# A change to a kernel

A Trainium2 kernel in raw Bass. Each change is traced through the code before it is run; then its result is given, and at the end why.

## The inputs

From the reference program:

~~~python
kernel_name = 'mk_adj_preln_d1_adj_r2_325dd4'
~~~

The reference program's inputs, by name, type and shape:

~~~text
x: float32 [128, 120, 512]
adj: float32 [120, 120]
L0_gnn_W1: float32 [512, 128]
L0_gnn_b1: float32 [128]
L0_gnn_W2: float32 [128, 512]
L0_gnn_b2: float32 [512]
L0_gnn_g_w: float32 [128, 120]
L0_gnn_g_b: float32 [128]
L0_gnn_th_w: float32 [128, 120]
L0_gnn_th_b: float32 [128]
L0_gnn_ph_w: float32 [128, 120]
L0_gnn_ph_b: float32 [128]
L0_gnn_wo_w: float32 [120, 128]
L0_gnn_wo_b: float32 [120]
L0_gnn_bn_gamma: float32 [120]
L0_gnn_bn_beta: float32 [120]
L0_gnn_bn_mean: float32 [120]
L0_gnn_bn_var: float32 [120]
~~~

## The kernel

This version passes the check below. Parts that the changes do not touch are left out, as marked.

~~~python
from contextlib import ExitStack
import numpy as np
import concourse.bass as bass
from concourse import mybir
from concourse.alu_op_type import AluOpType as ALU
F32, F32R = mybir.dt.float32, mybir.dt.float32r
ACT = mybir.ActivationFunctionType
AX = mybir.AxisListType.X
P = 128
N, D, HID, BATCH = 120, 512, 128, 128
N1 = N + 1
DC = D // P
HALF = D // 2
STEPS = N - 2
LEAF = 15
ROT = LEAF - 1
SWEEPS = 48
KS = 8
ROUNDS = 8
EPS = 2.0 ** -24
LN_EPS = 1e-5
BN_EPS = 1e-5
def shape_constants():
    p = np.arange(P)[:, None]
    n = np.arange(N)[None, :]
    parts = {
        "ident": p == np.arange(P)[None, :],
        "ones": np.ones((P, P)),
        "shift": p + 1 == n,
        "below": p > n,
        "unit": np.broadcast_to(np.arange(2 * N)[None, :] == N, (P, 2 * N)),
        "last": np.broadcast_to(p == N - 1, (P, P)),
        "index": np.broadcast_to(n, (P, N)),
        "row": p,
        "frac": np.broadcast_to(np.arange(1, KS + 1)[None, :], (P, KS)),
        "spread": p * KS + np.arange(1, KS + 1)[None, :],
        "tiny": np.full((P, 1), 1e-30),
    }
    at, col, arrays = {}, 0, []
    for name, v in parts.items():
        at[name] = (col, col + v.shape[1])
        col += v.shape[1]
        arrays.append(v.astype(np.float32))
    return np.ascontiguousarray(np.concatenate(arrays, 1)), at
class Chain:
    def __init__(self, engine, sem):
        self.engine, self.sem, self.n = engine, sem, 0
    def mark(self, ins):
        self.n += 1
        ins.then_inc(self.sem, 1)
    def wait(self, back=0):
        if self.n > back:
            self.engine.wait_ge(self.sem, self.n - back)
    def link(self, ins):
        self.mark(ins)
        self.wait()
    def reset(self):
        self.wait()
        self.engine.sem_clear(self.sem)
        self.n = 0
def gnn_block(nc, x, adj, W1, b1, W2, b2, g_w, g_b, th_w, th_b, ph_w, ph_b, wo_w, wo_b,
              bn_gamma, bn_beta, bn_mean, bn_var, consts, out, dbg=None):
    _, at = shape_constants()
    with ExitStack() as ctx:
        def sb(name, *shape):
            return ctx.enter_context(nc.sbuf_tensor(name, list(shape), F32))
        def sbr(name, *shape):
            return ctx.enter_context(nc.sbuf_tensor(name, list(shape), F32R))
        def sem(name):
            return ctx.enter_context(nc.semaphore(name))
        bank = [ctx.enter_context(nc.psum_tensor(f"bank{i}", [P, 512], F32)) for i in range(8)]
        C = sb("C", P, consts.shape[1])
        def const(name):
            return C[:, at[name][0]:at[name][1]]
        ident, ones, shift, below = (const(k) for k in ("ident", "ones", "shift", "below"))
        unit, last, index, row_no, frac, spread, tiny = (
            const(k) for k in ("unit", "last", "index", "row", "frac", "spread", "tiny"))
        w1_sb = sb("w1_sb", P, DC, HID)
        w2_sb = sb("w2_sb", P, D)
        b2_row = sb("b2_row", 1, D)
        b2_all = sb("b2_all", P, D)
        b1_col = sb("b1_col", P, 1)
        gwb = sb("gwb", P, N1)
        thb = sb("thb", P, N1)
        phb = sb("phb", P, N1)
        wo_sb = sb("wo_sb", P, HID)
        bn = sb("bn", P, 8)
        bnw = sb("bnw", P, 8)
        woS = sb("woS", P, HID)
        uiT = sb("uiT", P, N)
        id1 = sb("id1", P, N1)
        woU = sb("woU", P, N)
        A0 = sb("A0", P, N)
        col = sb("col", P, 16)
        L1 = sb("L1", P, N)
        L2 = sb("L2", P, N)
        LQ = sb("LQ", P, 2 * N)
        M = sb("M", P, N + 2 + 2 * N)
        XC, EC, MI = slice(0, 1), slice(1, 2), slice(2, N + 2)
        MA, MQ = slice(N + 2, 2 * N + 2), slice(2 * N + 2, 3 * N + 2)
        r1 = sb("r1", 1, 2 * N)
        pq = sb("pq", 1, 2 * N)
        vrow = sb("vrow", 1, N)
        nvrow = sb("nvrow", 1, N)
        junk = sb("junk", 1, N)
        sc = sb("sc", 1, 16)
        T = sb("T", P, 2 * N + 1)
        TD = sb("TD", P, 2 * N)
        QT = sb("QT", P, N)
        LT = sb("LT", P, 2 * LEAF + 1)
        lv = sb("lv", P, 4)
        lf = sb("lf", 1, 512)
        bi = sb("bi", P, 32)
        nE2 = sb("nE2", P, N)
        nEb = sb("nEb", P, N)
        sg = sb("sg", P, KS)
        Qs = sb("Qs", P, N, KS)
        rq = sb("rq", P, 2, KS)
        cnt = sb("cnt", P, KS)
        ev = sb("ev", P, 8, N + 2)
        sgn = sb("sgn", P, 128)
        Yt = sb("Yt", P, N)
        U = sb("U", P, N)
        xin = sb("xin", P, 2, D)
        st = sb("st", P, 2, 8)
        scr = sb("scr", P, D)
        rl = sb("rl", P, 2, D)
        rlT = sb("rlT", P, 2, DC, N)
        Y = sb("Y", P, BATCH * HID)
        yb = sb("yb", P, 2, HID)
        xres = sb("xres", P, 2, D)
        hT = sb("hT", P, 2, N)
        hTH = sbr("hTH", P, 2, N)
        hTL = sbr("hTL", P, 2, N)
        outA = sb("outA", P, D)
        outH = sbr("outH", P, 2, D)
        outL = sbr("outL", P, 2, D)
        psiH = sbr("psiH", P, 2, HALF)
        psiL = sbr("psiL", P, 2, HALF)
        w2H = sbr("w2H", P, D)
        w2L = sbr("w2L", P, D)
        fw = sb("fw", P, 3, HID)
        fwH = sbr("fwH", P, 3, HID)
        fwL = sbr("fwL", P, 3, HID)
        phP = sb("phP", P, 2, HALF)
        gP = sb("gP", P, 2, HALF)
        nmax = sb("nmax", P, 2, DC)
        ssum = sb("ssum", P, 2, DC)
        rsum = sb("rsum", P, 2, DC)
        pr = sb("pr", P, DC, HALF)
        prn = sb("prn", P, DC, HALF)
        prH = sbr("prH", P, 2, D)
        prL = sbr("prL", P, 2, D)
        gTH = sbr("gTH", P, 2, 2, N)
        gTL = sbr("gTL", P, 2, 2, N)
        res = sb("res", P, 2, D)
        s_w = sem("weights_loaded")
        s_v = sem("vector_step")
        s_setup = sem("setup_on_act")
        s_setp = sem("setup_on_pe")
        s_setv = sem("setup_on_dve")
        s_upd = sem("matrix_updated")
        s_x = sem("x_and_matrix_copied")
        s_e = sem("e_and_q_copied")
        s_xx = sem("x_squared")
        s_xd = sem("x_dots")
        s_px = sem("x_products")
        s_pe = sem("e_products")
        s_pq = sem("q_products")
        s_sq = sem("norm_ready")
        s_r1 = sem("pivot_row_copied")
        s_uv = sem("u_and_v_ready")
        s_lw = sem("leaf_square_ready")
        s_lr = sem("leaf_root_ready")
        s_tb = sem("tridiagonal_spread")
        s_ind = sem("shifts_compared")
        s_cs = sem("shifts_counted")
        s_xl = [sem("x_loaded_0"), sem("x_loaded_1")]
        s_ysum = sem("row_sum_ready")
        s_ymean = sem("row_mean_ready")
        s_yrelu = sem("relu_ready")
        s_ysq = sem("square_sum_ready")
# ... lines 183 to 211 left out
        s_exp = sem("exp_ready")
        s_rs = sem("reciprocal_ready")
        s_pn = sem("probs_normalised")
        s_ptmm = sem("probs_transposed")
        s_pt = sem("probs_upper_ready")
        s_ptl = sem("probs_lower_ready")
        s_fa = sem("out_in_final_sum")
        s_fin = sem("final_product")
        s_res = sem("result_ready")
        s_xr = [sem("residual_loaded_0"), sem("residual_loaded_1")]
        s_st = [sem("stored_0"), sem("stored_1")]
        s_dbg = sem("dbg")
        WEIGHTS = 18
        POOL0 = 4
        QC = slice(P, P + N)
        block = ctx.enter_context(nc.Block())
        def column(v, n):
            return v.rearrange("(n o) -> n o", o=1)
        @block.sync
        def _(sp):
            sp.dma_start(C[:, :], consts).then_inc(s_w, 16)
            sp.dma_start(A0[0:N, :], adj).then_inc(s_w, 16)
            for i, v in enumerate((bn_gamma, bn_beta, bn_mean, bn_var, wo_b)):
                sp.dma_start(bn[0:N, i:i + 1], column(v, N)).then_inc(s_w, 16)
            sp.dma_start(b1_col[:, :], column(b1, HID)).then_inc(s_w, 16)
            for t, w, b in ((gwb, g_w, g_b), (thb, th_w, th_b), (phb, ph_w, ph_b)):
                sp.dma_start(t[:, 0:N], w).then_inc(s_w, 16)
                sp.dma_start(t[:, N:N1], column(b, HID)).then_inc(s_w, 16)
            sp.dma_start(wo_sb[0:N, :], wo_w).then_inc(s_w, 16)
            sp.dma_start(w1_sb[:, :, :], W1.rearrange("(c p) h -> p c h", p=P)).then_inc(s_w, 16)
            sp.dma_start(w2_sb[:, :], W2).then_inc(s_w, 16)
            sp.dma_start(b2_row[:, :], b2.rearrange("(o d) -> o d", o=1)).then_inc(s_w, 16)
            def load_ln(b, par, free):
                if free:
                    sp.wait_ge(s_yrelu, b - 1)
                    sp.wait_ge(s_ysq, b - 1)
                sp.dma_start(xin[0:N, par, :], x[bass.ds(b, 1), :, :].rearrange("o n d -> (o n) d")).then_inc(s_xl[par], 16)
            load_ln(0, 0, False)
            load_ln(1, 1, False)
            with sp.Fori(1, BATCH // 2) as t:
                for par in range(2):
                    load_ln(2 * t + par, par, True)
            def load_res(b, par, free):
                if free:
                    sp.wait_ge(s_res, b - 1)
                sp.dma_start(xres[0:N, par, :], x[bass.ds(b, 1), :, :].rearrange("o n d -> (o n) d")).then_inc(s_xr[par], 16)
            def store(b, par):
                sp.wait_ge(s_res, b + 1)
                sp.dma_start(out[bass.ds(b, 1), :, :].rearrange("o n d -> (o n) d"), res[0:N, par, :]).then_inc(s_st[par], 16)
            load_res(0, 0, False)
            load_res(1, 1, False)
            with sp.Fori(1, BATCH // 2) as t:
                for par in range(2):
                    store(2 * t + par - 2, par)
                    load_res(2 * t + par, par, True)
            for par in range(2):
                store(BATCH - 2 + par, par)
            for par in range(2):
                sp.wait_ge(s_st[par], 16 * (BATCH // 2))
            if dbg is not None:
                sp.dma_start(dbg[:, 0:N], U[:, :]).then_inc(s_dbg, 16)
                sp.dma_start(dbg[:, N:3 * N + 1], T[:, :]).then_inc(s_dbg, 16)
                sp.wait_ge(s_dbg, 32)
        @block.vector
        def _(dve):
            ch = Chain(dve, s_v)
            TS, TT, STT = dve.tensor_scalar, dve.tensor_tensor, dve.scalar_tensor_tensor
            def dot(acc, a, b, op0=ALU.mult, op1=ALU.add, init=0.0):
                n = a.shape[-1]
                return dve.tensor_tensor_reduce(junk[0:1, 0:n], a, b, 1.0, init, op0, op1, acc)
            def absolute(to, a):
                return STT(out=to, in0=a, scalar=-1.0, in1=a, op0=ALU.mult, op1=ALU.max)
            def upper(to, a):
                return dve.tensor_copy(to, a)
            def lower(to, a, up):
                return TT(to, a, up.bitcast(F32), ALU.subtract)
            ch.mark(dve.memset(outA[:, :], 1.0))
            ch.mark(dve.memset(fw[:, :, :], 0.0))
            ch.mark(dve.memset(T[:, :], 0.0))
            ch.mark(dve.memset(U[:, :], 0.0))
            dve.wait_ge(s_w, 16 * WEIGHTS)
            A = A0[0:N, :]
            ch.mark(dve.tensor_copy(M[0:N, MI], ident[0:N, 0:N]))
            ch.mark(dve.tensor_reduce(col[0:N, 0:1], A, AX, ALU.add))
            ch.link(TT(L1[0:N, :], A, ident[0:N, 0:N], ALU.mult))
            ch.link(dve.tensor_reduce(col[0:N, 1:2], L1[0:N, :], AX, ALU.add))
            ch.link(TT(col[0:N, 2:3], col[0:N, 0:1], col[0:N, 1:2], ALU.subtract))
            dve.wait_ge(s_setp, 1)
            TT(col[0:N, 3:4], bank[0][0:N, 0:1], col[0:N, 2:3], ALU.add).then_inc(s_setv, 1)
            dve.wait_ge(s_setup, 1)
            ch.link(dve.reciprocal(col[0:N, 5:6], col[0:N, 4:5]))
            ch.link(TT(col[0:N, 6:7], col[0:N, 5:6], col[0:N, 5:6], ALU.mult))
            ch.link(TS(col[0:N, 6:7], col[0:N, 6:7], col[0:N, 3:4], -0.5, ALU.mult, ALU.mult))
            ch.link(TS(col[0:N, 7:8], col[0:N, 6:7], 1.5, col[0:N, 5:6], ALU.add, ALU.mult))
            TS(L2[0:N, :], ident[0:N, 0:N], col[0:N, 7:8], None, ALU.mult).then_inc(s_setv, 1)
            ch.link(STT(out=L1[0:N, :], in0=ident[0:N, 0:N], scalar=col[0:N, 3:4], in1=A,
                        op0=ALU.mult, op1=ALU.subtract))
            dve.wait_ge(s_setp, 2)
            STT(out=LQ[0:N, 0:N], in0=L1[0:N, :], scalar=col[0:N, 7:8], in1=bank[0][0:N, 0:N],
                op0=ALU.mult, op1=ALU.mult).then_inc(s_setv, 1)
            dve.wait_ge(s_setv, 3)
            dve.wait_ge(s_setp, 3)
            ch.link(TT(LQ[0:N, 0:N], bank[1][0:N, 0:N], LQ[0:N, 0:N], ALU.add))
            ch.link(TS(LQ[0:N, 0:N], LQ[0:N, 0:N], 0.5, None, ALU.mult))
            dve.tensor_copy(LQ[0:N, N:2 * N], ident[0:N, 0:N]).then_inc(s_setv, 1)
            tri, triQ, R, R2, RS, RD = bank[2], bank[0], bank[3], bank[4], bank[5], bank[6]
            ch.reset()
            with dve.Fori(0, STEPS // 2) as t:
                for k in (2 * t, 2 * t + 1):
                    col_k = tri[0:N, bass.ds(dve.snap(k), 1)]
                    below_k = C[0:N, bass.ds(dve.snap(k + at["below"][0]), 1)]
                    unit_k = C[0:1, bass.ds(dve.snap(k * -1 + (N - 1 + at["unit"][0])), N)]
                    dve.wait_ge(s_upd, k + 1)
                    TT(M[0:N, XC], col_k, below_k, ALU.mult).then_inc(s_x, 1)
                    dve.tensor_copy(M[0:N, MA], tri[0:N, 0:N]).then_inc(s_x, 1)
                    dve.wait_ge(s_xd, k + 1)
                    ch.mark(TS(sc[:, 0:1], RD[0:1, 0:1], 1e-30, None, ALU.max))
                    ch.mark(TS(sc[:, 2:3], RD[0:1, 1:2], 0.0, 0.5, ALU.is_ge, ALU.subtract))
                    ch.wait()
                    dve.wait_ge(s_sq, k + 1)
                    ch.link(dve.reciprocal(sc[:, 4:5], sc[:, 3:4]))
                    ch.link(STT(out=sc[:, 5:6], in0=sc[:, 4:5], scalar=sc[:, 0:1], in1=sc[:, 3:4],
                                op0=ALU.mult, op1=ALU.add))
                    ch.link(TT(sc[:, 6:7], sc[:, 5:6], sc[:, 2:3], ALU.mult))
                    ch.mark(STT(out=sc[:, 7:8], in0=RD[0:1, 1:2], scalar=2.0, in1=sc[:, 6:7],
                                op0=ALU.mult, op1=ALU.add))
                    dve.wait_ge(s_px, k + 1)
                    ch.mark(STT(out=vrow[:, :], in0=unit_k,
                                scalar=sc[:, 6:7], in1=R[0:1, 0:N], op0=ALU.mult, op1=ALU.add))
                    ch.wait(back=1)
                    ch.mark(STT(out=sc[:, 8:9], in0=sc[:, 7:8], scalar=sc[:, 6:7], in1=sc[:, 0:1],
                                op0=ALU.mult, op1=ALU.add))
                    dve.wait_ge(s_r1, k + 1)
                    ch.mark(STT(out=pq[:, 0:N], in0=r1[:, 0:N], scalar=sc[:, 6:7],
                                in1=R[0:1, N:2 * N], op0=ALU.mult, op1=ALU.add))
                    ch.wait(back=1)
                    ch.mark(dve.reciprocal(sc[:, 9:10], sc[:, 8:9]))
                    ch.wait(back=1)
                    ch.mark(dot(sc[:, 10:11], pq[:, 0:N], vrow[:, :]))
                    dve.wait_ge(s_pq, k + 1)
                    ch.mark(STT(out=pq[:, N:2 * N], in0=r1[:, N:2 * N], scalar=sc[:, 6:7],
                                in1=RS[0:1, QC], op0=ALU.mult, op1=ALU.add))
                    ch.wait(back=1)
                    ch.mark(STT(out=sc[:, 11:12], in0=sc[:, 10:11], scalar=-1.0, in1=sc[:, 9:10],
                                op0=ALU.mult, op1=ALU.mult))
                    TS(nvrow[:, :], vrow[:, :], sc[:, 9:10], -2.0, ALU.mult, ALU.mult).then_inc(s_uv, 1)
                    ch.wait()
                    STT(out=pq[:, 0:N], in0=vrow[:, :], scalar=sc[:, 11:12], in1=pq[:, 0:N],
                        op0=ALU.mult, op1=ALU.add).then_inc(s_uv, 1)
                ch.reset()
            dve.wait_ge(s_upd, STEPS + 1)
            ch.mark(TT(TD[0:N, 0:N], tri[0:N, 0:N], ident[0:N, 0:N], ALU.mult))
            ch.mark(TT(TD[0:N, N:2 * N], tri[0:N, 0:N], shift[0:N, :], ALU.mult))
            dve.tensor_copy(QT[0:N, :], triQ[0:N, 0:N]).then_inc(s_setv, 1)
            dve.wait_ge(s_tb, 1)
            ch.link(dve.tensor_copy(T[:, 0:2 * N], bank[3][:, 0:2 * N]))
            a, e = T[:, 0:N], T[:, N:2 * N]
            lo, w, wk, t0, t1 = (bi[:, i:i + 1] for i in range(5))
            lam, half = bi[:, 5:6], bi[:, 6:7]
            def bisect(n, a, e, an, first_round=False):
                h = (n + 1) // 2
                rad, tmp, Q = ev[:, 0, 0:n], ev[:, 1, 0:n], Qs[:, 0:n, :]
                ch.mark(absolute(rad, e))
                ch.mark(absolute(tmp, an))
                ch.mark(TT(nE2[:, 0:n], e, e, ALU.mult))
# ... lines 377 to 522 left out
            def dot2(to, acc, a, b, init=0.0):
                return dve.tensor_tensor_reduce(to, a, b, 1.0, init, ALU.mult, ALU.add, acc)
# ... lines 525 to 722 left out
            dve.wait_ge(s_setp, 6)
            ch.mark(TT(uiT[0:N, :], bank[2][0:N, N:2 * N], ident[0:N, 0:N], ALU.add))
            ch.mark(dve.tensor_copy(U[0:N, :], bank[2][0:N, 0:N]))
            gam_, beta_, mean_, var_, wob_ = (bn[0:N, i:i + 1] for i in range(5))
# ... lines 727 to 735 left out
            ch.link(TT(sc_, sc_, gam_, ALU.mult))
            ch.mark(dve.tensor_copy(id1[0:N, 0:N], ident[0:N, 0:N]))
            ch.mark(TS(id1[0:N, N:N1], t8, sc_, beta_, ALU.mult, ALU.add))
            TS(woS[0:N, :], wo_sb[0:N, :], sc_, None, ALU.mult).then_inc(s_setv, 1)
# ... lines 740 to 753 left out
            def keep_out(b, par):
                dve.wait_ge(s_omm, b + 1)
                if not isinstance(b, int) or b >= 1:
                    dve.wait_ge(s_ol, b)
                TT(outA[0:N, :], bank[1][0:N, :], b2_all[0:N, :], ALU.add).then_inc(s_o, 1)
                if not isinstance(b, int) or b >= 2:
                    dve.wait_ge(s_fa, b - 1)
                dve.wait_ge(s_o, b + 1)
                upper(outH[0:N1, par, :], outA[0:N1, :]).then_inc(s_oh, 1)
            def lower_h(b, par):
                dve.wait_ge(s_h, b + 1)
                lower(hTL[:, par, :], hT[:, par, :], hTH[:, par, :]).then_inc(s_hl, 1)
            def lower_psi_g(b, par):
                dve.wait_ge(s_ps, b + 1)
                lower(psiL[0:N1, par, :], bank[2][0:N1, 0:HALF], psiH[0:N1, par, :]).then_inc(s_psl, 1)
                dve.wait_ge(s_gt, b + 1)
                lower(gTL[:, par, :, :], bank[3][:, 0:2 * N].rearrange("p (m n) -> p m n", m=2),
                      gTH[:, par, :, :]).then_inc(s_gtl, 1)
            def pool_phi(b, par):
                dve.wait_ge(s_phmm, b + 1)
                if not isinstance(b, int) or b >= 2:
                    dve.wait_ge(s_gtmm, b - 1)
                dve.tensor_reduce(phP[:, par, :], bank[2][:, :].rearrange("p (m t) -> p m t", t=2),
                                  AX, ALU.max).then_inc(s_ph, 1)
            def pool_g(b, par):
                dve.wait_ge(s_gmm, b + 1)
                dve.tensor_reduce(gP[:, par, :], bank[3][:, :].rearrange("p (m t) -> p m t", t=2),
                                  AX, ALU.max).then_inc(s_g, 1)
            def scores_max(b, par):
                dve.wait_ge(s_fmm, b + 1)
                for h in range(2):
                    dve.tensor_reduce(nmax[:, par, 2 * h:2 * h + 2],
                                      bank[4 + h][:, :].rearrange("p (c m) -> p c m", c=2),
                                      AX, ALU.max, negate=True).then_inc(s_mx, 1)
            def sums(b, par):
                dve.wait_ge(s_exp, DC * (b + 1))
                dve.reciprocal(rsum[:, par, :], ssum[:, par, :]).then_inc(s_rs, 1)
            def lower_probs(b, par):
                for m in range(2):
                    dve.wait_ge(s_pt, 2 * b + m + 1)
                    lower(prL[:, m, :], bank[6 + m][:, :], prH[:, m, :]).then_inc(s_ptl, 1)
            def residual(b, par):
                dve.wait_ge(s_fin, b + 1)
                dve.wait_ge(s_xr[par], 8 * (b + 2 - par))
                if not isinstance(b, int) or b >= 2:
                    dve.wait_ge(s_st[par], 8 * (b - par))
                TT(res[0:N, par, :], bank[0][0:N, :], xres[0:N, par, :], ALU.add).then_inc(s_res, 1)
            def turn(b, par, more=True):
                pool_phi(b, par)
                if not isinstance(b, int) or b >= 1:
                    sums(b - 1, 1 - par)
                pool_g(b, par)
                if more:
                    lower_h(b + 1, 1 - par)
                lower_psi_g(b, par)
                if more:
                    keep_out(b + 1, 1 - par)
                if not isinstance(b, int) or b >= 1:
                    lower_probs(b - 1, 1 - par)
                scores_max(b, par)
                if not isinstance(b, int) or b >= 1:
                    residual(b - 1, 1 - par)
            lower_h(0, 0)
            keep_out(0, 0)
            turn(0, 0)
            with dve.Fori(0, BATCH // 2 - 1) as t:
                for par in range(2):
                    turn(2 * t + par + 1, 1 - par)
            turn(BATCH - 1, 1, more=False)
            sums(BATCH - 1, 1)
            lower_probs(BATCH - 1, 1)
            residual(BATCH - 1, 1)
        @block.scalar
        def _(act):
            act.wait_ge(s_setv, 1)
            act.activation(col[0:N, 4:5], col[0:N, 3:4], ACT.Sqrt).then_inc(s_setup, 1)
            tri, triQ, R, R2, RS, RD = bank[2], bank[0], bank[3], bank[4], bank[5], bank[6]
            def row_sum(b, par):
                act.wait_ge(s_xl[par], 8 * (b + 2 - par))
                if not isinstance(b, int) or b >= 1:
                    act.wait_ge(s_ysq, b)
                act.activation(scr[0:N, :], xin[0:N, par, :], ACT.Copy,
                               accum_out=st[0:N, par, 0:1]).then_inc(s_ysum, 1)
            def relu_squares(b, par):
                act.wait_ge(s_ymean, b + 1)
                if not isinstance(b, int) or b >= 2:
                    act.wait_ge(s_ytr, b - 1)
                act.activation(rl[0:N, par, :], xin[0:N, par, :], ACT.Relu,
                               bias=st[0:N, par, 1:2]).then_inc(s_yrelu, 1)
                act.wait_ge(s_ysum, b + 1)
                if not isinstance(b, int) or b >= 2:
                    act.wait_ge(s_pool, b + POOL0 - 1)
                act.activation(scr[0:N, :], xin[0:N, par, :], ACT.Square, bias=st[0:N, par, 1:2],
                               accum_out=st[0:N, par, 2:3]).then_inc(s_ysq, 1)
            def keep_relu_t(b, par):
                act.wait_ge(s_ytr, b + 1)
                if not isinstance(b, int) or b >= 2:
                    act.wait_ge(s_ymm, b - 1)
                act.activation(rlT[:, par, :, :], bank[7][:, 0:DC * N].rearrange("p (c n) -> p c n", c=DC),
                               ACT.Copy).then_inc(s_yev, 1)
            def keep_first(b, par):
                act.wait_ge(s_ymm, b + 1)
                act.wait_ge(s_yrstd, b + 1)
                act.activation(Y[0:N, bass.ds(b * HID, HID)], bank[1][0:N, 0:HID], ACT.Copy,
                               scale=st[0:N, par, 5:6]).then_inc(s_act, 1)
            def ln_turn(k, par):
                if not isinstance(k, int) or k >= 0:
                    keep_first(k, par)
                if not isinstance(k, int) or k + 3 < BATCH:
                    row_sum(k + 3, 1 - par)
                if not isinstance(k, int) or -2 <= k < BATCH - 2:
                    keep_relu_t(k + 2, par)
                if not isinstance(k, int) or k + 3 < BATCH:
                    relu_squares(k + 3, 1 - par)
            ln_turn(-3, 1)
            ln_turn(-2, 0)
            ln_turn(-1, 1)
            with act.Fori(0, STEPS // 2) as t:
                for par in range(2):
                    k = 2 * t + par
                    act.wait_ge(s_upd, k + 1)
                    act.activation(M[0:N, EC], C[0:N, bass.ds(k + 1, 1)], ACT.Copy).then_inc(s_e, 1)
                    act.activation(M[0:N, MQ], triQ[0:N, 0:N], ACT.Copy).then_inc(s_e, 1)
                    act.wait_ge(s_xx, k + 1)
                    act.activation(sc[:, 3:4], RS[0:1, 0:1], ACT.Sqrt, bias=tiny[0:1]).then_inc(s_sq, 1)
                    act.wait_ge(s_pe, k + 1)
                    act.activation(r1[:, :], R2[0:1, 0:2 * N], ACT.Copy).then_inc(s_r1, 1)
                    ln_turn(k, par)
            for k in range(STEPS, BATCH):
                ln_turn(k, k % 2)
            def leaf_root(s):
                act.wait_ge(s_lw, s + 1)
                act.activation(lf[:, 418:419], lf[:, 417:418], ACT.Sqrt, bias=tiny[0:1]).then_inc(s_lr, 1)
            with act.Fori(0, SWEEPS) as s:
                leaf_root(s)
            act.wait_ge(s_setv, 8)
            act.activation(bi[:, 7:8], bi[:, 3:4], ACT.Sqrt).then_inc(s_setup, 1)
            act.wait_ge(s_setv, 11)
            act.activation(bnw[0:N, 1:2], bnw[0:N, 0:1], ACT.Sqrt).then_inc(s_setup, 1)
            def stage1(b, par):
                act.wait_ge(s_hmm, b + 1)
                if not isinstance(b, int) or b >= 2:
                    act.wait_ge(s_omm, b - 1)
                act.activation(hTH[:, par, :], bank[1][:, 0:N], ACT.Relu, bias=b1_col[:, :])
                act.activation(hT[:, par, :], bank[1][:, 0:N], ACT.Relu, bias=b1_col[:, :]).then_inc(s_h, 1)
            def stage1b(b, par):
                act.wait_ge(s_psmm, b + 1)
                if not isinstance(b, int) or b >= 2:
                    act.wait_ge(s_fmm, b - 1)
                act.activation(psiH[0:N1, par, :], bank[2][0:N1, 0:HALF], ACT.Copy).then_inc(s_ps, 1)
                act.wait_ge(s_gtmm, b + 1)
                if not isinstance(b, int) or b >= 2:
                    act.wait_ge(s_fin, b - 1)
                act.activation(gTH[:, par, :, :], bank[3][:, 0:2 * N].rearrange("p (m n) -> p m n", m=2),
                               ACT.Copy).then_inc(s_gt, 1)
            def softmax(b, par):
                if not isinstance(b, int) or b >= 1:
                    act.wait_ge(s_pn, 2 * b)
                    act.wait_ge(s_rs, b)
                for c in range(DC):
                    if c % 2 == 0:
                        act.wait_ge(s_mx, 2 * b + c // 2 + 1)
                    act.activation(pr[:, c, :], bank[4 + c // 2][:, HALF * (c % 2):HALF * (c % 2 + 1)],
                                   ACT.Exp, bias=nmax[:, par, c:c + 1],
                                   accum_out=ssum[:, par, c:c + 1]).then_inc(s_exp, 1)
            def stage2(b, par):
                if not isinstance(b, int) or b >= 1:
                    act.wait_ge(s_fin, b)
                for m in range(2):
                    act.wait_ge(s_ptmm, 2 * b + m + 1)
                    act.activation(prH[:, m, :], bank[6 + m][:, :], ACT.Copy).then_inc(s_pt, 1)
            def turn(b, par, more=True):
                if more:
                    stage1(b + 1, 1 - par)
                stage1b(b, par)
                if not isinstance(b, int) or b >= 1:
                    stage2(b - 1, 1 - par)
                softmax(b, par)
            act.wait_ge(s_fold, 1)
            stage1(0, 0)
            turn(0, 0)
            with act.Fori(0, BATCH // 2 - 1) as t:
                for par in range(2):
                    turn(2 * t + par + 1, 1 - par)
            turn(BATCH - 1, 1, more=False)
            stage2(BATCH - 1, 1)
        @block.gpsimd
        def _(pool):
            pool.memset(bi[:, 8:9], -0.5).then_inc(s_pool, 1)
            pool.memset(bi[:, 9:10], -1.0 / D).then_inc(s_pool, 1)
            pool.memset(bi[:, 10:11], D * LN_EPS).then_inc(s_pool, 1)
            pool.wait_ge(s_w, 16 * WEIGHTS)
            pool.tensor_scalar(w1_sb[:, :, :], w1_sb[:, :, :], float(D) ** 0.5, 1.0, ALU.mult,
                               ALU.mult).then_inc(s_pool, 1)
            pool.wait_ge(s_pool, POOL0)
            def ln(b, par):
                pool.wait_ge(s_ysum, b + 1)
                if not isinstance(b, int) or b >= 2:
                    pool.wait_ge(s_ysq, b - 1)
                pool.tensor_tensor(st[0:N, par, 1:2], st[0:N, par, 0:1], bi[0:N, 9:10],
                                   ALU.mult).then_inc(s_ymean, 1)
                pool.wait_ge(s_ysq, b + 1)
                pool.tensor_tensor(st[0:N, par, 3:4], st[0:N, par, 2:3], bi[0:N, 10:11],
                                   ALU.add).then_inc(s_pool, 1)
                pool.wait_ge(s_pool, b + POOL0 + 1)
                if not isinstance(b, int) or b >= 2:
# ... lines 960 to 963 left out
            ln(1, 1)
            with pool.Fori(1, BATCH // 2) as t:
                for par in range(2):
                    ln(2 * t + par, par)
            def normalise(b, par):
                pool.wait_ge(s_rs, b + 1)
                if not isinstance(b, int) or b >= 1:
                    pool.wait_ge(s_ptmm, 2 * b)
                for c in range(0, DC, DC // 2):
                    half_ = slice(c, c + DC // 2)
                    pool.tensor_tensor(prn[:, half_, :], pr[:, half_, :],
                                       rsum[:, par, half_].unsqueeze(2).broadcast_to([P, DC // 2, HALF]),
                                       ALU.mult).then_inc(s_pn, 1)
            def fetch(b, par):
                pool.wait_ge(s_act, b + 1)
                if not isinstance(b, int) or b >= 2:
                    pool.wait_ge(s_hmm, b - 1)
                pool.tensor_copy(yb[0:N, par, :], Y[0:N, bass.ds(b * HID, HID)]).then_inc(s_yb, 1)
            def lower_out(b, par):
                pool.wait_ge(s_oh, b + 1)
                pool.tensor_tensor(outL[0:N1, par, :], outA[0:N1, :], outH[0:N1, par, :].bitcast(F32),
                                   ALU.subtract).then_inc(s_ol, 1)
            fetch(0, 0)
            lower_out(0, 0)
            fetch(1, 1)
            fetch(2, 0)
            lower_out(1, 1)
            normalise(0, 0)
            with pool.Fori(0, BATCH // 2 - 2) as t:
                for par in range(2):
                    fetch(2 * t + par + 3, 1 - par)
                    lower_out(2 * t + par + 2, par)
                    normalise(2 * t + par + 1, 1 - par)
            fetch(BATCH - 1, 1)
            for b in (BATCH - 2, BATCH - 1):
                lower_out(b, b % 2)
                normalise(b - 1, (b - 1) % 2)
            normalise(BATCH - 1, 1)
        @block.tensor
        def _(pe):
            mm = pe.matmul
            tri, triQ, R, R2, RS, RD = bank[2], bank[0], bank[3], bank[4], bank[5], bank[6]
            pe.wait_ge(s_w, 16 * WEIGHTS)
            mm(bank[0][0:N, 0:1], A0[0:N, :], ones[0:N, 0:1], start=True, stop=True).then_inc(s_setp, 1)
            pe.wait_ge(s_setv, 2)
            mm(bank[0][0:N, 0:N], ones[0:N, 0:N], L2[0:N, :], start=True, stop=True).then_inc(s_setp, 1)
            pe.wait_ge(s_setv, 3)
            pe.transpose(bank[1][0:N, 0:N], LQ[0:N, 0:N], ident[0:N, 0:N]).then_inc(s_setp, 1)
            pe.wait_ge(s_setv, 4)
            mm(tri[0:N, 0:N], ident[0:N, 0:N], LQ[0:N, 0:N], start=True, stop=True,
               skip_group_check=True)
            mm(triQ[0:N, 0:N], ident[0:N, 0:N], LQ[0:N, N:2 * N], start=True, stop=True,
               skip_group_check=True).then_inc(s_upd, 1)
            def transposes(b, par):
                pe.wait_ge(s_yrelu, b + 1)
                if not isinstance(b, int) or b >= 1:
                    pe.wait_ge(s_yev, b)
                for c in range(DC):
                    last_ = pe.transpose(bank[7][:, c * N:(c + 1) * N], rl[0:N, par, c * P:(c + 1) * P],
                                         ident[0:N, 0:N])
                last_.then_inc(s_ytr, 1)
            def first_begin(b, par):
                pe.wait_ge(s_yev, b + 1)
                if not isinstance(b, int) or b >= 1:
                    pe.wait_ge(s_act, b)
                for c in range(DC // 2):
                    mm(bank[1][0:N, 0:HID], rlT[:, par, c, :], w1_sb[:, c, :], start=c == 0, stop=False,
                       skip_group_check=True)
            def first_end(b, par):
                for c in range(DC // 2, DC):
                    last_ = mm(bank[1][0:N, 0:HID], rlT[:, par, c, :], w1_sb[:, c, :], start=False,
                               stop=c == DC - 1, skip_group_check=True)
                last_.then_inc(s_ymm, 1)
            transposes(0, 0)
            transposes(1, 1)
            pe.wait_ge(s_pool, POOL0)
            first_begin(0, 0)
            first_end(0, 0)
            with pe.Fori(0, STEPS // 2) as t:
                for par in range(2):
                    k = 2 * t + par
                    pe.wait_ge(s_x, 2 * k + 1)
                    pe.wait_ge(s_e, 2 * k + 1)
                    mm(RS[0:1, 0:1], M[0:N, XC], M[0:N, XC], start=True, stop=True).then_inc(s_xx, 1)
                    mm(RD[0:1, 0:2], M[0:N, XC], M[0:N, 0:2], start=True, stop=True).then_inc(s_xd, 1)
                    pe.wait_ge(s_x, 2 * k + 2)
                    mm(R[0:1, 0:2 * N], M[0:N, XC], M[0:N, 2:2 * N + 2], start=True, stop=True,
                       skip_group_check=True).then_inc(s_px, 1)
                    pe.wait_ge(s_e, 2 * k + 2)
                    mm(R2[0:1, 0:2 * N], M[0:N, EC], M[0:N, N + 2:3 * N + 2], start=True,
                       stop=True).then_inc(s_pe, 1)
                    pe.wait_ge(s_sq, k + 1)
                    mm(RS[0:1, QC], M[0:N, XC], M[0:N, MQ], start=True, stop=True,
                       skip_group_check=True).then_inc(s_pq, 1)
                    transposes(k + 2, par)
                    first_begin(k + 1, 1 - par)
                    pe.wait_ge(s_uv, 2 * k + 2)
                    mm(tri[0:N, 0:N], nvrow[0:1, :], pq[0:1, 0:N], start=False, stop=True,
                       skip_group_check=True)
                    mm(tri[0:N, 0:N], pq[0:1, 0:N], nvrow[0:1, :], start=False, stop=True,
                       skip_group_check=True)
                    mm(triQ[0:N, 0:N], nvrow[0:1, :], pq[0:1, N:2 * N], start=False, stop=True,
                       skip_group_check=True).then_inc(s_upd, 1)
                    first_end(k + 1, 1 - par)
            pe.wait_ge(s_setv, 5)
            mm(bank[3][:, 0:2 * N], ones[0:N, :], TD[0:N, :], start=True, stop=True).then_inc(s_tb, 1)
            for k in range(STEPS, BATCH):
                if k + 2 < BATCH:
                    transposes(k + 2, k % 2)
                if k + 1 < BATCH:
                    first_begin(k + 1, (k + 1) % 2)
                    first_end(k + 1, (k + 1) % 2)
            pe.wait_ge(s_setv, 6)
            for i in range(3):
                l_ = pe.transpose(bank[3][0:1, 16 * i:16 * i + LEAF], lv[0:LEAF, i:i + 1], ident[0:LEAF, 0:LEAF])
            l_.then_inc(s_tb, 1)
            pe.wait_ge(s_ind, 1)
            for i in range(KS):
                l_ = mm(bank[3][0:N, 0:1], Qs[:, :, :].rearrange("p i k -> p (i k)")[0:N, i * N:(i + 1) * N],
                        ones[0:N, 0:1], start=i == 0, stop=i == KS - 1)
            l_.then_inc(s_cs, 1)
            z, lam = ev[0:N, 5, 0:N], bi[0:N, 5:6]
            pe.wait_ge(s_act, BATCH)
            pe.wait_ge(s_setv, 8)
            mm(bank[3][0:N, 0:1], ones[0:1, 0:N], lf[0:1, 500:501], start=True, stop=True)
            mm(bank[1][:, 0:1], last[0:N, :], lam,
               start=True, stop=True).then_inc(s_tb, 1)
            pe.wait_ge(s_setv, 9)
            pe.transpose(bank[1][0:N, 0:N], z, ident[0:N, 0:N]).then_inc(s_setp, 2)
            pe.wait_ge(s_setv, 10)
            mm(bank[2][0:N, 0:N], QT[0:N, :], Yt[0:N, :], start=True, stop=True)
            mm(bank[2][0:N, N:2 * N], Yt[0:N, :], QT[0:N, :], start=True, stop=True).then_inc(s_setp, 1)
            pe.wait_ge(s_setv, 12)
            mm(bank[1][0:N1, 0:N], id1[0:N, :], uiT[0:N, :], start=True, stop=True)
            mm(bank[1][:, 128:128 + N], woS[0:N, :], uiT[0:N, :], start=True, stop=True)
            pe.transpose(bank[3][0:N1, 0:HID], gwb[:, :], ident[:, :])
            pe.transpose(bank[3][0:N1, HID:2 * HID], phb[:, :], ident[:, :])
            mm(bank[4][:, :], ones[0:1, :], b2_row[0:1, :], start=True, stop=True).then_inc(s_setp, 1)
            pe.wait_ge(s_fold, 1)
            def parts(to, a, b, start=True, stop=True):
                for i, (p, q) in enumerate(((0, 0), (1, 0), (0, 1))):
                    l_ = mm(to, a[p], b[q], start=start and i == 0, stop=stop and i == 2)
                return l_
            def h_of(b, par):
                if not isinstance(b, int) or b >= 1:
                    pe.wait_ge(s_o, b)
                pe.wait_ge(s_yb, b + 1)
                mm(bank[1][:, 0:N], yb[0:N, par, :], U[0:N, :], start=True, stop=True).then_inc(s_hmm, 1)
            def out_of(b, par):
                pe.wait_ge(s_hl, b + 1)
                parts(bank[1][0:N, :], (hTH[:, par, :], hTL[:, par, :]), (w2H[:, :], w2L[:, :])).then_inc(s_omm, 1)
            def phi_g(b, par):
                pe.wait_ge(s_oh, b + 1)
                if not isinstance(b, int) or b >= 1:
                    pe.wait_ge(s_psl, b)
                    pe.wait_ge(s_gtl, b)
                oh_, ol_ = outH[0:N1, par, :], outL[0:N1, par, :]
                wh = [fwH[0:N1, i, :] for i in range(2)]
                wl = [fwL[0:N1, i, :] for i in range(2)]
                mm(bank[2][:, :], wh[1], oh_, start=True, stop=False)
                mm(bank[2][:, :], wl[1], oh_, start=False, stop=False)
                mm(bank[3][:, :], wh[0], oh_, start=True, stop=False)
                mm(bank[3][:, :], wl[0], oh_, start=False, stop=False)
                pe.wait_ge(s_ol, b + 1)
                mm(bank[2][:, :], wh[1], ol_, start=False, stop=True).then_inc(s_phmm, 1)
                mm(bank[3][:, :], wh[0], ol_, start=False, stop=True).then_inc(s_gmm, 1)
            def psi_gt(b, par):
                pe.wait_ge(s_ph, b + 1)
                mm(bank[2][0:N1, 0:HALF], thb[:, :], phP[:, par, :], start=True, stop=True).then_inc(s_psmm, 1)
                pe.wait_ge(s_g, b + 1)
                for m in range(2):
                    l_ = mm(bank[3][:, m * N:(m + 1) * N], gP[:, par, m * P:(m + 1) * P], woU[:, :],
                            start=True, stop=True)
                l_.then_inc(s_gtmm, 1)
            def scores(b, par):
                pe.wait_ge(s_psl, b + 1)
                if not isinstance(b, int) or b >= 1:
                    pe.wait_ge(s_exp, DC * b)
                for c in range(DC):
                    cs_ = slice(c * P, (c + 1) * P)
                    l_ = parts(bank[4 + c // 2][:, HALF * (c % 2):HALF * (c % 2 + 1)],
                               (outH[0:N1, par, cs_], outL[0:N1, par, cs_]),
                               (psiH[0:N1, par, :], psiL[0:N1, par, :]))
                l_.then_inc(s_fmm, 1)
            def turn_probs(b, par):
                if not isinstance(b, int) or b >= 1:
                    pe.wait_ge(s_ptl, 2 * b)
                for h in range(2):
                    pe.wait_ge(s_pn, 2 * b + h + 1)
                    for m in range(2):
                        for c in range(h * DC // 2, (h + 1) * DC // 2):
                            l_ = pe.transpose(bank[6 + m][:, c * P:(c + 1) * P],
                                              prn[:, c, m * P:(m + 1) * P], ident[:, :])
                        if h == 1:
                            l_.then_inc(s_ptmm, 1)
            def final_a(b, par):
                if not isinstance(b, int) or b >= 1:
                    pe.wait_ge(s_res, b)
                parts(bank[0][0:N, :], (fwH[0:N1, 2, 0:N], fwL[0:N1, 2, 0:N]),
                      (outH[0:N1, par, :], outL[0:N1, par, :]), stop=False).then_inc(s_fa, 1)
            def final_b(b, par):
                pe.wait_ge(s_gtl, b + 1)
                for m in range(2):
                    pe.wait_ge(s_ptl, 2 * b + m + 1)
                    l_ = parts(bank[0][0:N, :], (gTH[:, par, m, :], gTL[:, par, m, :]),
                               (prH[:, m, :], prL[:, m, :]), start=False, stop=m == 1)
                l_.then_inc(s_fin, 1)
# ... lines 1171 to 1194 left out
_INS = ["x", "adj", "L0_gnn_W1", "L0_gnn_b1", "L0_gnn_W2", "L0_gnn_b2", "L0_gnn_g_w", "L0_gnn_g_b",
        "L0_gnn_th_w", "L0_gnn_th_b", "L0_gnn_ph_w", "L0_gnn_ph_b", "L0_gnn_wo_w", "L0_gnn_wo_b",
        "L0_gnn_bn_gamma", "L0_gnn_bn_beta", "L0_gnn_bn_mean", "L0_gnn_bn_var"]
def kernel(**inputs):
# ... lines 1199 to 1204 left out
    for name in _INS:
        a = _np.ascontiguousarray(inputs[name])
        arrays[f"in_{name}_dram"] = a
        args.append(nc.dram_tensor(f"in_{name}_dram", a.shape, _mybir.dt.from_np(a.dtype), kind="ExternalInput").ap())
    consts, _ = shape_constants()
    arrays["consts_dram"] = consts
    args.append(nc.dram_tensor("consts_dram", consts.shape, _mybir.dt.float32, kind="ExternalInput").ap())
    args.append(nc.dram_tensor("out_0_dram", (BATCH, N, D), _mybir.dt.float32, kind="ExternalOutput").ap())
# ... lines 1213 to 1216 left out
~~~

## The check

Each version is built for the chip and then run in the instruction-level simulator with its race detector on. The run must end, and the outputs must be finite and agree with the reference within bounds. A version can fail by a data race, a semaphore race, a deadlock, NaN or inf, wrong values, a read of memory that it has not written, or a refusal by the build. The simulator fills memory that was never written with NaN and refuses most reads of bytes that still belong to an earlier tile. The race detector takes semaphore waits and drains, with what follows from them, as order. Queue order serves between TensorE's matmuls and transposes, except in the row-tile case below; on another engine it does not order a compute instruction's write after an earlier compute instruction's read, whatever the distance. It also counts as data races, when nothing orders them, two engines on one PSUM bank and 32-partition quadrant, reads included; two matmuls from different row tiles of one tiling mode into one bank and quadrant; and two Pool instructions in which different Q7 cores both read or both write the same 16 partitions, the cores being counted from each operand's start partition. A wait on an engine's compute instruction covers its earlier compute instructions. Most reads of SBUF or PSUM bytes last written under another tensor's name are refused, padding included.

## Change 1, to the kernel above

~~~diff
--- before.py
+++ after.py
@@ -95,9 +95,9 @@
         L1 = sb("L1", P, N)
         L2 = sb("L2", P, N)
         LQ = sb("LQ", P, 2 * N)
-        M = sb("M", P, N + 2 + 2 * N)
-        XC, EC, MI = slice(0, 1), slice(1, 2), slice(2, N + 2)
-        MA, MQ = slice(N + 2, 2 * N + 2), slice(2 * N + 2, 3 * N + 2)
+        M = sb("M", P, 3 + 2 * N)
+        XC, EC, AEC = slice(0, 1), slice(1, 2), slice(2, 3)
+        MA, MQ = slice(3, N + 3), slice(N + 3, 2 * N + 3)
         r1 = sb("r1", 1, 2 * N)
         pq = sb("pq", 1, 2 * N)
         vrow = sb("vrow", 1, N)
@@ -291,7 +291,6 @@
             ch.mark(dve.memset(U[:, :], 0.0))
             dve.wait_ge(s_w, 16 * WEIGHTS)
             A = A0[0:N, :]
-            ch.mark(dve.tensor_copy(M[0:N, MI], ident[0:N, 0:N]))
             ch.mark(dve.tensor_reduce(col[0:N, 0:1], A, AX, ALU.add))
             ch.link(TT(L1[0:N, :], A, ident[0:N, 0:N], ALU.mult))
             ch.link(dve.tensor_reduce(col[0:N, 1:2], L1[0:N, :], AX, ALU.add))
@@ -873,6 +872,7 @@
                     k = 2 * t + par
                     act.wait_ge(s_upd, k + 1)
                     act.activation(M[0:N, EC], C[0:N, bass.ds(k + 1, 1)], ACT.Copy).then_inc(s_e, 1)
+                    act.activation(M[0:N, AEC], tri[0:N, bass.ds(k + 1, 1)], ACT.Copy).then_inc(s_e, 1)
                     act.activation(M[0:N, MQ], triQ[0:N, 0:N], ACT.Copy).then_inc(s_e, 1)
                     act.wait_ge(s_xx, k + 1)
                     act.activation(sc[:, 3:4], RS[0:1, 0:1], ACT.Sqrt, bias=tiny[0:1]).then_inc(s_sq, 1)
@@ -1043,15 +1043,17 @@
                 for par in range(2):
                     k = 2 * t + par
                     pe.wait_ge(s_x, 2 * k + 1)
-                    pe.wait_ge(s_e, 2 * k + 1)
+                    pe.wait_ge(s_e, 3 * k + 1)
                     mm(RS[0:1, 0:1], M[0:N, XC], M[0:N, XC], start=True, stop=True).then_inc(s_xx, 1)
                     mm(RD[0:1, 0:2], M[0:N, XC], M[0:N, 0:2], start=True, stop=True).then_inc(s_xd, 1)
+                    pe.transpose(R[0:1, 0:N], M[0:N, XC], ident[0:N, 0:N])
                     pe.wait_ge(s_x, 2 * k + 2)
-                    mm(R[0:1, 0:2 * N], M[0:N, XC], M[0:N, 2:2 * N + 2], start=True, stop=True,
+                    mm(R[0:1, N:2 * N], M[0:N, XC], M[0:N, MA], start=True, stop=True,
                        skip_group_check=True).then_inc(s_px, 1)
-                    pe.wait_ge(s_e, 2 * k + 2)
-                    mm(R2[0:1, 0:2 * N], M[0:N, EC], M[0:N, N + 2:3 * N + 2], start=True,
-                       stop=True).then_inc(s_pe, 1)
+                    pe.wait_ge(s_e, 3 * k + 3)
+                    pe.transpose(R2[0:1, 0:N], M[0:N, AEC], ident[0:N, 0:N])
+                    mm(R2[0:1, N:2 * N], M[0:N, EC], M[0:N, MQ], start=True, stop=True,
+                       skip_group_check=True).then_inc(s_pe, 1)
                     pe.wait_ge(s_sq, k + 1)
                     mm(RS[0:1, QC], M[0:N, XC], M[0:N, MQ], start=True, stop=True,
                        skip_group_check=True).then_inc(s_pq, 1)
~~~

### Trace

1. The hunks, in order.
- Hunk 1: `M` shrinks from 362 to 243 columns. `XC` = 0, `EC` = 1, new `AEC` = 2, `MA` = 3:123, `MQ` = 123:243; `MI` is gone.
- Hunk 2: the VectorE copy of `ident` into `M[0:N, MI]` is removed, with its `ch.mark` on `s_v`.
- Hunk 3: ScalarE gains a copy of `tri[0:N, k+1]` (PSUM `bank[2]`) into `M[0:N, AEC]`, with one more increment of `s_e`.
- Hunk 4: TensorE waits on `s_e` become `3k+1` and `3k+3`. `R` (`bank[3]`) is filled by a transpose of `XC` and a matmul on `MA`; `R2` (`bank[4]`) by a transpose of `AEC` and a matmul on `MQ`.

2. Layout. `RD[0:1, 0:2]` still reads `M[0:N, 0:2]`, which holds x and e. `MA` and `MQ` are each 120 wide and end at column 243, the width of `M`. The printed uses of `M` all go through these names. `M` shrinks, so no space sum is needed.

3. The removed copy. No wait goes with it. `Chain` counts in Python: the next lines, `ch.mark(tensor_reduce)` and `ch.link(TT(L1...))`, give n = 6 where it was 7, and the wait follows n. `MI` appears in no printed line after the change. Some VectorE lines are left out (bisect, counts, twisted) and are not guessed at.

4. Counting `s_e`. Each step now increments three times, in the order `EC`, `AEC`, `MQ`.
- k = 0: values 1, 2, 3; TensorE waits for 1 and 3.
- k = 59: values 178, 179, 180; waits for 178 and 180.
- k = 117: values 352, 353, 354; waits for 352 and 354.

All increments come from ScalarE, and step k+1's increments stand behind `s_upd >= k + 2`. Each wait is met by exactly one increment. `3k+1` covers `EC` for `RD`; `3k+3` covers `AEC` and `MQ`. The old final count was 236. Is 354 too large? `s_exp` reaches `DC * BATCH` = 480 in the same kernel, so a count above 256 is already in use. No cycle appears, since the new copy waits only on `s_upd`.

5. The SBUF side of the new copy. `M[0:N, AEC]` is written by ScalarE before its first read, by the `s_e >= 3` wait. Could the write at step k+1 overtake the transpose of step k that reads it? It stands after `act.wait_ge(s_upd, k + 2)`, and `s_upd` is incremented by the `triQ` matmul, which TensorE issues after that transpose. The check counts a wait on an instruction as covering the engine's earlier ones, so this closes. The index k+1 runs from 1 to 118, inside the 120 written columns of `tri`. ScalarE reading fp32 from PSUM is legal. Its neighbours write columns 1 and 123:243, which are disjoint from column 2.

6. The PSUM side of the new copy. `tri` is `bank[2]`. Who else touches `bank[2]` in step k? VectorE does:
- `dve.wait_ge(s_upd, k + 1)`
- `TT(M[0:N, XC], col_k, below_k, ALU.mult).then_inc(s_x, 1)`, with `col_k = tri[0:N, k]`
- `dve.tensor_copy(M[0:N, MA], tri[0:N, 0:N]).then_inc(s_x, 1)`

ScalarE does, after the change:
- `act.wait_ge(s_upd, k + 1)`
- the `EC` copy from `C`
- `act.activation(M[0:N, AEC], tri[0:N, bass.ds(k + 1, 1)], ACT.Copy)`

Both read partitions 0 to 119, so all four quadrants of `bank[2]`. Before the change ScalarE read only `triQ` (`bank[0]`) here, and VectorE alone read `bank[2]`.

7. Does anything order the ScalarE read after the VectorE reads? Take k = 0. Before the new copy ScalarE has waited on `s_setv >= 1`, on the waits inside `ln_turn(-3)`, `ln_turn(-2)` and `ln_turn(-1)` (`s_xl`, `s_ysq`, `s_ymean`, `s_ysum`, `s_ytr`), and on `s_upd >= 1`. The `s_ytr` increments come from `transposes(0, 0)` and `transposes(1, 1)`, which TensorE issues before its loop and before any wait on `s_x`. None of these follows from `s_x`. ScalarE never waits on `s_x` itself, and its first wait that follows from it, `s_xx >= 1`, stands after the new copy.

8. Does anything order it the other way? VectorE's two reads stand behind `s_upd >= 1` only. Its next wait, `s_xd >= 1`, comes after both reads. So neither direction holds: one increment of `s_upd` releases both engines onto `bank[2]`. The same shape repeats at k = 59 (`s_upd >= 60`, columns 59 and 60) and at k = 117 (`s_upd >= 118`). The Trainium skill, page "PSUM — Partial Sum Buffer", states that a ScalarE read paired with a VectorE read on one bank and quadrant raises the collision error, even at disjoint columns, and that the readers mostly get wrong data. The check counts such a pair as a data race, reads included. This fault depends on no timing and first exists at k = 0.

9. The new ScalarE read against TensorE's writes to `tri`. The update matmuls follow `pe.wait_ge(s_e, 3 * k + 3)` in TensorE's queue, so they come after the read. The earlier writes are covered by `s_upd`. That pair is closed.

10. The write of `R[0:1, 0:N]` now stands ahead of `pe.wait_ge(s_x, 2 * k + 2)`. Can it meet VectorE's reads of `R` from step k-1? Those reads (`vrow`, `pq[:, 0:N]`) precede the two `s_uv` increments on VectorE, and TensorE waited for `s_uv >= 2k` in step k-1. Its input `XC` is covered by `s_x >= 2k+1`. `s_px` sits on the later matmul, and VectorE reads `R` only after it.

11. `R2` against ScalarE's `r1` copy of step k-1. That copy precedes the `s_e` increments of step k on ScalarE, and `s_e >= 3k+1` covers it. `s_pe` sits on the last of the two writes.

12. Accumulation bits and values. The second write to each bank has `start=True`. The same page states that this clears written-bits and leaves data, so columns 0:120 of `R` and `R2` keep the transposed rows. `R[0:N]` is x transposed, equal to x times the identity. `R2[0:N]` was row k+1 of `tri` and is now column k+1. These agree up to rounding, because `LQ` is symmetrised and the two updates are mirror outer products. Whether that rounding stays within bounds cannot be settled by reading.

13. Legality of the transposes. Input [120, 1], identity [120, 120], fp32 output [1, 120] at partition 0: out = in.T times identity, and the shapes agree. Operands start at partition 0 and span 120 rows, like the neighbouring matmul, so no second row tile writes the bank. No printed rule refuses them, though the `ident` operand form inside `Fori` is the builder's to accept; `transposes` uses that form there as well.

14. Weighing. The semaphore counts, the SBUF accesses and the writes to `R` and `R2` close on named waits. The unordered ScalarE and VectorE reads of `bank[2]` are certain on every schedule and are met in the first Householder step, before any output exists to compare. A rounding difference from step 12 would come later and is only possible. The forecast is a data race, a PSUM bank conflict on `bank[2]` at k = 0.

Verdict before the run: it fails with a data race (chance of passing: 3 in 100).

### Result

The version failed with a data race.

~~~text
PsumBankConflict: PSUM bank conflict (core 0): Activation READ(bank2) and the earlier DVE READ(bank2) both use PSUM bank 2, partitions 0-31, and nothing orders them: the earlier instruction is DVE instruction #21 and engine Activation is only synchronized with DVE instructions through #19.
Prior Instruction I-206 : DVE TensorCopy out=[dt.float32@M_set+3:[[243, 120], [1, 120]]] in=[dt.float32@bank2_set:[[512, 120], [1, 120]]]  update:S[x_and_matrix_copied]++1
Current Instruction I-3249 : ACT Activation out=[dt.float32@M_set+2:[[243, 120], [1, 1]]] in=[dt.float32@bank2_set:R[Activation_tmp_3247][[512, 120], [1, 1]], 0, 1, 0] func=ActivationFunctionType.Copy  update:S[e_and_q_copied]++1
~~~

## Trying a fix

Steps 6 to 8 found this: the Activation READ filling `M` column 2 and DVE TensorCopy #21 filling `M` from column 3 share bank 2, while Activation is synchronized only through DVE #19. A repair must order the new copy after both reads, hence after `s_x >= 2 * k + 2`.

~~~diff
--- before.py
+++ after.py
@@ -873,4 +873,5 @@
                     act.wait_ge(s_upd, k + 1)
                     act.activation(M[0:N, EC], C[0:N, bass.ds(k + 1, 1)], ACT.Copy).then_inc(s_e, 1)
+                    act.wait_ge(s_x, 2 * k + 2)
                     act.activation(M[0:N, AEC], tri[0:N, bass.ds(k + 1, 1)], ACT.Copy).then_inc(s_e, 1)
                     act.activation(M[0:N, MQ], triQ[0:N, 0:N], ACT.Copy).then_inc(s_e, 1)
~~~

The wait covers both VectorE reads of `tri`; the next ones need `s_upd >= k + 2`, which follows `s_e >= 3 * k + 3`. No cycle forms: both `s_x` increments need only `s_upd >= k + 1` in step k, and `EC` is copied before the wait. Counts on `s_e` stay, and the next `s_x` increment follows through `s_upd`. The main remaining risk is rounding from reading a column in place of a row, which should stay small. Chance of passing: 87 in 100.

The patched version passed the check.

The run confirms the order on `s_x` and the counts up to 354 in the simulator; the patched version was not run on a chip. The patch cures the fault: VectorE's reads of `bank[2]` now end before ScalarE's begins. It gives up the overlap of those reads, and the `MQ` copy, queued behind `AEC`, now waits too. Issuing `MQ` before the wait would free it, since `3 * k + 3` covers both. The try says that a repair must put the new copy after both reads, which is too strict: VectorE's reads could instead wait for the copy, or VectorE could make the copy itself. Neither was tried.

## Why change 1 failed

The rule is the check's and is also in the Trainium skill, "PSUM — Partial Sum Buffer": two engines on one bank and quadrant collide, reads against reads included, and readers mostly get wrong data. Check and page agree, so a chip would be harmed where the reads overlap. Before the change, VectorE's reads of `tri` were safe because ScalarE did not read `bank[2]` in that loop.

The trace in hindsight. Steps 6 to 8 decided it.

Step 2 says that the printed uses of `M` all go through the names; the matmul into `RD` reads `M[0:N, 0:2]` by number, as the step itself notes, and stays inside `M`.

Step 6 is too wide in "Before the change ScalarE read only `triQ` (`bank[0]`) here": in that loop it also read `RS` (`bank[5]`), `R2` (`bank[4]`) and, through `ln_turn`, `bank[1]` and `bank[7]`; it did not read `bank[2]`.

Step 4 has a false number: `DC * BATCH` is 4 times 128, so `s_exp` reaches 512 and not 480; that a count above 256 is already in use still holds. Step 7's list of waits leaves out `s_pool`, which `relu_squares(2, 0)` waits on inside `ln_turn(-1, 1)`; GpSimd's increments of it do not follow from `s_x`, so the step's conclusion stands.

Step 3 rested on `MI` being absent from left-out lines. The patched version keeps the transposes, the layout and the `s_e` counts up to 354, so the doubts of steps 3, 4, 12 and 13 are settled for the build and the simulator.

To carry over. When a change adds an access to a PSUM tensor, list every access by another engine to that bank and quadrant, in the same step or a neighbouring one, and find what orders the two: a wait or a drain, directly or through other engines. Two readers on different engines, released by the same semaphore and ordered by no other wait, are unordered.
